# A change to a kernel

A Trainium2 kernel in raw Bass. Each change is traced through the code before it is run; then its result is given, and at the end why.

## The inputs

From the reference program:

~~~python
kernel_name = 'mk_gnn_ffn_d4_gnn_r8_af9ec4'
~~~

The reference program's inputs, by name, type and shape:

~~~text
x: float32 [384, 512]
src: int32 [6144]
dst: int32 [6144]
L0_gnn_Wv: float32 [512, 512]
L0_gnn_bv: float32 [512]
L0_gnn_Ww: float32 [1024, 1024]
L0_gnn_bw: float32 [1024]
L0_gnn_Wa: float32 [128, 1]
L0_gnn_ba: float32 [1]
L0_gnn_gamma: float32 [512]
L0_gnn_beta: float32 [512]
L1_gnn_W0: float32 [512, 512]
L1_gnn_b0: float32 [512]
L1_gnn_W1: float32 [512, 512]
L1_gnn_b1: float32 [512]
L1_gnn_W2: float32 [512, 512]
L1_gnn_b2: float32 [512]
L1_gnn_gn_weight: float32 [512]
L1_gnn_gn_bias: float32 [512]
L1_gnn_gn_mean_scale: float32 [512]
L1_ffn_w_up: float32 [256, 512]
L1_ffn_w_down: float32 [512, 256]
L2_gnn_W: float32 [512, 512]
L2_gnn_b: float32 [512]
L2_ffn_w_gating: float32 [512, 6]
L2_ffn_gamma: float32 [512]
L2_ffn_w1: float32 [6, 512, 256]
L2_ffn_w2: float32 [6, 256, 512]
L3_gnn_W_self: float32 [512, 512]
L3_gnn_W_neigh: float32 [512, 512]
L3_gnn_bias: float32 [512]
L3_gnn_gamma: float32 [512]
L3_gnn_beta: float32 [512]
L3_ffn_gate_w: float32 [64, 512]
L3_ffn_gate_b: float32 [64]
L3_ffn_w1: float32 [64, 512, 256]
L3_ffn_w3: float32 [64, 512, 256]
L3_ffn_w2: float32 [64, 256, 512]
~~~

## The kernel

This version passes the check below. Parts that the changes do not touch are left out, as marked.

~~~python
from contextlib import ExitStack
import concourse.bass as bass
from concourse import mybir
N = 384
D = 512
E = 6144
P = 128
NT = N // P
KD = D // P
ET = E // P
H = 8
HD = D // H
HW = 2 * HD
HV = HD + 1
F1 = 256
E2, F2 = 6, 256
E3, F3 = 64, 256
# ... lines 18 to 20 left out
EPS = 1e-5
NEG = -3.0e38
NEG_FLOOR = -1.0e37
# ... lines 24 to 34 stand in the diff
NOV = 8
OVER = 32
NTILE = E3 // 2 + NOV // 4
# ... lines 38 to 52 left out
AX = mybir.AxisListType.X
def build(nc, a, out):
    ctx = ExitStack()
    with ctx:
# ... lines 57 to 59 left out
        def S(name):
            if name not in sems:
                sems[name] = ctx.enter_context(nc.semaphore(name))
            return sems[name]
        tab_src = nc.dram_tensor("tab_src", (N, ROW), f32, kind="Internal").ap()
        tab_dst = nc.dram_tensor("tab_dst", (N, ROW), f32, kind="Internal").ap()
        score = nc.dram_tensor("score", (N * N, H), f32, kind="Internal").ap()
        tok_tab = nc.dram_tensor("tok_tab", (TOK, D), f32, kind="Internal").ap()
        slot_tab = nc.dram_tensor("slot_tab", (N * E3, 4), i32, kind="Internal").ap()
        pick_out = nc.dram_tensor("pick_out", (N * K3, D), f32, kind="Internal").ap()
        with nc.sbuf_tensor("R1", [P, 18432], f32) as R1:
# ... lines 71 to 73 left out
        with nc.sbuf_tensor("R2", [P, 18688], f32) as R2:
# ... lines 75 to 78 left out
        WK = R1[:, 15360:18432]
# ... lines 80 to 88 left out
        identb = sb("identb", P, bf16)
# ... lines 90 to 93 left out
        iota_h = sb("iota_h", N, f16)
# ... lines 95 to 107 left out
        xT = xT_s[:, :].rearrange("p (k n) -> p k n", k=KD)
        cnt = cnt_s[:, :].rearrange("p (t n) -> p t n", t=NT)
        cntI = cntI_s[:, :].rearrange("p (t n) -> p t n", t=NT)
        src_i, dst_i, row_i = (e_i[:, j * ET:(j + 1) * ET] for j in range(3))
        src_f, dst_f, key_f, dup_f = (e_f[:, j * ET:(j + 1) * ET] for j in range(4))
        src_h, dst_h = e_h[:, 0:ET], e_h[:, ET:2 * ET]
        w_e3 = w_e[:, :].rearrange("p (t h) -> p t h", h=H)
        rec4 = rec[:, :].rearrange("p (t k c) -> p t k c", t=NT, k=K3)
        def r1(o, n, **kw):
            return R1[:, o:o + n]
        Ww = r1(0, 8192).rearrange("p (c n) -> p c n", c=8)
        Wv = r1(8192, 2048).rearrange("p (k n) -> p k n", k=KD)
# ... lines 120 to 127 stand in the diff
        mtf = [r1(3072 * j, 3072) for j in range(NT)]
        half_max = R2[:, 1024:2560]
        pT = [xT_s[:, 512 * j:512 * j + 512] for j in range(3)] + [r1(10240 + 512 * j, 512) for j in range(15)]
        wbuf = [r1(3072 * j, 3072) for j in range(5)] + [R2[:, 7680 + 3072 * j:10752 + 3072 * j] for j in range(3)] + [own[:, 0:3072] for own in late]
        w13 = [w[:, 0:2048].rearrange("p (k n) -> p k n", k=KD) for w in wbuf]
        w2e = [w[:, 2048:3072].rearrange("p (c n) -> p c n", c=2) for w in wbuf]
        L1W = R2[:, 0:6144].rearrange("p (l k n) -> p l k n", l=3, k=KD)
        F2W2 = R2[:, 0:6144].rearrange("p (e c n) -> p e c n", e=E2, c=2)
        F2W1 = R2[:, 6144:12288].rearrange("p (e k n) -> p e k n", e=E2, k=KD)
        L2W = R2[:, 12288:14336].rearrange("p (k n) -> p k n", k=KD)
# ... lines 138 to 141 left out
        V = [R2[:, o:o + H * HV].rearrange("p (h c) -> p h c", c=HV) for o in (B0, B0 + H * HV, B0 + 5120)]
        wu = R2[:, B0 + 1536:B0 + 2560]
        wd = R2[:, B0 + 2560:B0 + 3584]
        bvr = R2[:, B0 + 3584:B0 + 4096]
        g0r = R2[:, B0 + 4096:B0 + 4608]
        b0r = R2[:, B0 + 4608:B0 + 5120]
        bwr = R2[:, B0 + 5120:B0 + 6144]
        oh = R2[:, 0:768].bitcast(bf16).rearrange("p (b s n) -> p b s n", b=2, s=2)
        war = R2[:, 768:896]
        bar = R2[:, 896:897]
# ... lines 152 to 162 left out
        hmid = [R2[:, 3584 + F3 * j:3584 + F3 * j + F3] for j in range(2)]
# ... lines 164 to 183 left out
        tok_w4 = tok_w[:, :].rearrange("p (t e c) -> p t e c", t=NT, e=E3)
# ... lines 185 to 204 left out
        pb = [ctx.enter_context(nc.psum_tensor(f"bank{j}", [P, 512], f32)) for j in range(8)]
        pbh = [b[:, :].bitcast(bf16) for b in pb]
# ... lines 207 to 215 left out
        def V_(name, n):
            if name not in small:
                small[name] = sm[:, used[0]:used[0] + n]
                used[0] += n
                assert used[0] <= 1536
            return small[name]
# ... lines 222 to 224 left out
        def rest(eng, one_expert, before=None, after=None):
# ... lines 226 to 237 left out
        def _(sp):
            sp.dma_start(x3, xin.rearrange(tiles, p=P)).then_inc(S("x_loaded"), 16)
            sp.dma_start(src_i, srcd.rearrange("(p t) -> p t", p=P)).then_inc(S("edges_loaded"), 16)
            sp.dma_start(dst_i, dstd.rearrange("(p t) -> p t", p=P)).then_inc(S("edges_loaded"), 16)
            ww = a["L0_Ww"].rearrange("(c p) n -> p c n", p=P)
            for row, name in ((war, "L0_Wa"), (bar, "L0_ba")):
# ... lines 244 to 246 left out
            sp.dma_start(bwr, a["L0_bw"].partition_broadcast(P)).then_inc(S("Ww_loaded_dst"), 16)
            for t in range(NT):
                sp.wait_ge(S("src_rows_ready"), 2 * t + 2)
# ... lines 250 to 256 stand in the diff
                sp.dma_start(row, a[name].partition_broadcast(P)).then_inc(S("Wv_loaded"), 16)
            sp.dma_start(wu.rearrange("p (k n) -> p k n", k=KD), a["L1_wu"].rearrange(chunks, p=P)).then_inc(S("bit_w_loaded"), 16)
            sp.dma_start(wd.rearrange("p (k n) -> p k n", k=2), a["L1_wd"].rearrange(chunks, p=P)).then_inc(S("bit_w_loaded"), 16)
            sp.wait_ge(S("consts_ready"), 1)
            spare = tok_tab[0:2 * P, :].rearrange("(p c) (j d) -> p c j d", c=2, d=P)[:, 1]
            sp.dma_start(spare, ident[:, None, :].to_broadcast([P, D // P, P])).then_inc(S("tokens_stored"), 16)
# ... lines 263 to 266 left out
            sp.wait_ge(S("V_ready"), NT)
            for j in range(2):
                sp.wait_ge(S(f"scores_stored{j}"), 8 * ET)
            own = score[0:N * P, :].rearrange("(p n) h -> p n h", p=P)
            sp.dma_start(mt[0][:, 0:N // 2], own[:, 0:N // 2]).then_inc(S("half_back"), 16)
            sp.dma_start(mt[0][:, N // 2:N], own[:, N // 2:N]).then_inc(S("read_back0"), 16)
            for i in range(1, NT):
                sp.dma_start(mt[i], score[N * P * i:N * P * (i + 1), :].rearrange("(p n) h -> p n h", p=P)).then_inc(S(f"read_back{i}"), 16)
            for j, name in enumerate(("L2_b", "L3_bias", "L3_gamma", "L3_beta")):
                sp.dma_start(rows[:, D * j:D * j + D], a[name].partition_broadcast(P)).then_inc(S("rows_loaded"), 16)
# ... lines 277 to 297 left out
            for t in range(NT):
                sp.wait_ge(S("xn_ready"), nth("8", t + 1))
                own = tok_tab[0:2 * P, :].rearrange("(p c) d -> p c d", c=2)[:, 0, :] if t == 0 else tok_tab[P + P * t:2 * P + P * t, :]
                sp.dma_start(own, xn3[:, t]).then_inc(S("tokens_stored"), 16)
# ... lines 302 to 311 left out
            for e in range(E3, E3 + NOV):
                over_e = sp.value_load(over_id[0:1, e - E3:e - E3 + 1], min_val=0, max_val=E3 - 1)
                sp.wait_ge(S("y_psum"), tile_of(e - NWB) + 1)
                sp.dma_start(wbuf[e % NWB], a["L3_w"][bass.ds(over_e, 1)].rearrange("e p n -> p (e n)")).then_inc(S(f"expert_w{e % NWB}"), 16)
            def load_rest(sp, s, e, nth_):
                sp.wait_ge(S("rest_turn"), nth_)
                sp.dma_start(rest_rec[:, :], slot_tab.rearrange("(s p e) c -> s p e c", s=NT, p=P)[s, :, bass.ds(e, 1), :]).then_inc(S("rest_loaded"), 16)
                sp.dma_start(wbuf[0], a["L3_w"][bass.ds(e, 1)].rearrange("e p n -> p (e n)")).then_inc(S("rest_loaded"), 16)
# ... lines 320 to 325 left out
        def _(pool):
            done = [0]
            def step(ins):
# ... lines 329 to 358 left out
            step(pool.memset(V_("zero", 1), 0.0))
            step(pool.memset(V_("minus_round", 1), -ROUND))
            step(pool.memset(V_("plus_round", 1), ROUND))
            step(pool.iota(rec4[:, 0, :, 0], pattern=[[0, K3]], base=0, channel_multiplier=2))
            step(pool.iota(rec4[:, 1:NT, :, 0], pattern=[[P, NT - 1], [0, K3]], base=2 * P, channel_multiplier=1))
            pool.iota(rec4[:, :, :, 1], pattern=[[P * K3, NT], [1, K3]], base=0, channel_multiplier=K3).then_inc(S("consts_ready"), 1)
            pool.memset(ga[NGF - 1], NEG).then_inc(S("no_token_ready"), 1)
            pool.wait_ge(S("no_token_ready"), 5)
            fill = score.rearrange("n h -> (n h)").rearrange("(q p c) -> q p c", p=P, c=1024)
            for q in range(9):
# ... lines 369 to 386 stand in the diff
                pool.wait_ge(S("w_ready"), t + 1)
                if t >= 2:
                    pool.wait_ge(S(f"scores_stored{t % 2}"), 16 * (t // 2))
                pool.indirect_dma_start(out=score[:, :], out_offset=bass.IndirectOffsetOnAxis(ap=row_i[:, t:t + 1], axis=0),
                                        in_=w_e3[:, t, :], in_offset=None, bounds_check=N * N - 1,
                                        oob_is_err=False).then_inc(S(f"scores_stored{t % 2}"), 16)
            for t in range(NEARLY):
                gather_src(t)
            pool.wait_ge(S("dst_rows_stored"), 16 * NT)
            for t in range(4):
# ... lines 397 to 411 stand in the diff
            pool.wait_ge(S("tokens_stored"), 16 * (NT + 1))
            def gather_tokens(i):
# ... lines 414 to 420 left out
                pool.indirect_dma_start(out=xg[j], out_offset=None, in_=tok_tab[:, :],
                                        in_offset=bass.IndirectOffsetOnAxis(ap=slot_tok[:, i:i + 1], axis=0),
# ... lines 423 to 439 left out
            def move_rest(pool, s, e, nth_):
                pool.wait_ge(S("rest_loaded"), nth_ * 32)
                hold(0)
                pool.indirect_dma_start(out=xg[0], out_offset=None, in_=tok_tab[:, :],
                                        in_offset=bass.IndirectOffsetOnAxis(ap=rest_rec[:, 0:1], axis=0),
                                        bounds_check=TOK - 1, oob_is_err=False).then_inc(S("rest_gathered"), 16)
                pool.wait_ge(S("rest_combined"), nth_)
# ... lines 447 to 449 left out
        def _(pe):
# ... lines 451 to 455 left out
            def project(t, bank, lhsT, rhs, cols_=slice(0, 512), chunks_=range(KD)):
                for k in chunks_:
                    last = pe.matmul(pb[bank][:, cols_], lhsT[:, k, P * t:P * t + P], rhs[:, k, :],
                                     start=(k == chunks_[0]), stop=(k == chunks_[-1]))
                return last
# ... lines 461 to 474 left out
            for t in range(NT):
# ... lines 476 to 478 left out
                for half in range(2):
                    if t:
                        pe.wait_ge(S("src_half_ready"), 2 * (t - 1) + half + 1)
                    project(t, 3 + half, xT, Ww[:, 0:4, D * half:D * half + D]).then_inc(S("src_rows_psum"), 1)
                    if t == 0:
                        if half == 0:
                            pe.wait_ge(S("edge_idx_ready"), 1)
                        keys(half)
            pe.wait_ge(S("Ww_loaded_dst"), 32)
            for t in range(NT):
                for half in range(2):
                    if t:
                        pe.wait_ge(S("dst_half_ready"), 2 * (t - 1) + half + 1)
# ... lines 492 to 511 stand in the diff
            for t in range(NT):
                for s in range(NT):
# ... lines 514 to 520 stand in the diff
                pe.wait_ge(S("shifted_ready"), NT * i + c + 1)
                for half in range(2):
                    u = 2 * (NT * i + c) + half
                    if u >= 2:
                        pe.wait_ge(S("probs_ready"), u - 1)
                    for j in range(4):
                        last = pe.transpose(pb[u % 2][:, P * j:P * j + P], mt[i][:, P * c:P * c + P, 4 * half + j], ident[:, :])
                    last.then_inc(S("scoresT_psum"), 1)
            def attend(i, c):
                pe.wait_ge(S("probs_ready"), 2 * (NT * i + c) + 2)
                if i == NT - 1 and c == 0:
                    pe.wait_ge(S("half_sc_ready"), 1)
# ... lines 533 to 547 left out
            for l in range(3):
                pe.wait_ge(S(f"L1W{l}_loaded"), 16)
                if l == 0:
                    for t in range(NT):
                        pe.wait_ge(S("xT_ready"), nth("3", t + 1))
                        project(t, 3 + t, xT, L1W[:, l]).then_inc(S("hw_psum"), 1)
# ... lines 554 to 606 left out
            for t in range(NT):
                pe.wait_ge(S("xT_ready"), nth("5", t + 1))
                project(t, 3 + t, xT, L2W).then_inc(S("graph5_psum"), 1)
# ... lines 610 to 703 left out
            def find_slots(i):
# ... lines 705 to 710 left out
                for e, part in parts(i):
                    for t in range(NT):
                        own = tok_w4[:, t, e, :] if e < E3 else over_tw4[:, t, e - E3, :]
# ... lines 714 to 751 left out
            def down(i):
# ... lines 753 to 755 left out
                else:
                    pe.wait_ge(S("place_used"), 1)
# ... lines 758 to 770 left out
            def combine(i):
                pe.wait_ge(S("spread_ready"), i + 1)
                pe.wait_ge(S("y_low_ready"), i + 1)
                for t in range(NT):
                    for c in range(2):
                        last = pe.matmul(pb[t][:, :], spread[i % NSM][:, P * t:P * t + P], y_part[i % 2][c], start=(i == 0 and c == 0), stop=False, skip_group_check=True)
# ... lines 777 to 779 left out
            find_part(1, 0, 1, F3).then_inc(S("slots_psum"), 1)
            pick_first_tokens()
            pe.wait_ge(S("slot_onehot"), 4 * NT)
            pe.wait_ge(S("early_codes"), 2)
# ... lines 784 to 790 stand in the diff
            find_part(2, 1, 4, F3 + 8).then_inc(S("slots_psum"), 1)
            transpose_tokens(1)
            find_slots(3)
# ... lines 794 to 809 left out
            def multiply_rest(pe, s, e, nth_):
                pe.wait_ge(S("rest_gathered"), nth_ * 16)
                for k in range(KD):
                    last = pe.transpose(pb[3][:, P * k:P * k + P], xg[0][:, P * k:P * k + P], ident[:, :])
                last.then_inc(S("rest_psum"), 1)
                pe.wait_ge(S("rest_evacuated"), nth_ * 4 - 3)
# ... lines 816 to 822 stand in the diff
                pe.wait_ge(S("rest_evacuated"), nth_ * 4 - 1)
                for c in range(2):
# ... lines 825 to 831 stand in the diff
            rest(pe, multiply_rest)
        @block.scalar
        def _(act_):
            def copy_T(norm, t):
                act_.wait_ge(S("xT_psum"), nth(norm, t + 1))
                act_.activation(xT[:, :, P * t:P * t + P], pb[t][:, :].rearrange("p (k n) -> p k n", k=KD), ACT.Copy).then_inc(S("xT_ready"), 1)
# ... lines 838 to 848 left out
            def row_root(t):
                roots((V_("rstd", 3)[:, t:t + 1], V_("mv", 6)[:, 2 * t + 1:2 * t + 2], LN_EPS))
# ... lines 851 to 855 left out
                copy_T("1", t)
            for t in range(NT):
# ... lines 858 to 864 stand in the diff
                    act_.activation(own, own, ACT.Copy, accum_out=w_e3[:, t, h:h + 1]).then_inc(S("heads_summed"), 1)
            for u in range(2 * NT * NT):
# ... lines 867 to 870 left out
                act_.activation(ye[:, t], ye[:, t], ACT.Exp).then_inc(S("yexp_ready"), 1)
            dv = V_("dis", 3), V_("dinv", 3), dinv_bc[:, :]
# ... lines 873 to 879 stand in the diff
            for t in range(NT):
                copy_T("3", t)
            for l in range(3):
                act_.wait_ge(S("hw_psum"), NT * l + 2)
                act_.activation(xws[:, 1, :], pb[4][:, :], ACT.Copy, scale=V_("dinv", 3)[:, 1:2]).then_inc(S("hw1_ready"), 1)
# ... lines 885 to 894 left out
            def take_convolved(t):
                act_.wait_ge(S("h_out_psum"), t + 1)
                act_.activation(x3[:, t, :], pb[3 + t][:, :], ACT.Copy).then_inc(S("x_ready"), 1)
# ... lines 898 to 911 left out
            for t in range(NT):
                act_.activation(xws[:, t, :], b2r, ACT.Copy, scale=V_("dis", 3)[:, t:t + 1]).then_inc(S("bias5_ready"), 1)
# ... lines 914 to 961 left out
            act_.activation(xeT[0], pb[3][:, :].rearrange("p (k n) -> p k n", k=KD), ACT.Copy).then_inc(S("xeT_ready"), 1)
            def copy_hT(i):
# ... lines 964 to 966 left out
                act_.activation(hT[i % 2], pb[6][:, 0:F3].rearrange("p (c n) -> p c n", c=2), ACT.Copy).then_inc(S("hT8_ready"), 1)
# ... lines 968 to 995 left out
        def _(dve):
            issued = [0]
            def go(ins):
                issued[0] += 1
                return ins.then_inc(S("dve_step"), 1)
# ... lines 1001 to 1005 left out
            def bc(ap, shape):
                return ap.to_broadcast(shape)
            ts, tt, stt = dve.tensor_scalar, dve.tensor_tensor, dve.scalar_tensor_tensor
            st = V_("st", 18).rearrange("p (t c) -> p t c", t=NT)
            mv = V_("mv", 6).rearrange("p (t c) -> p t c", t=NT)
            rstd = V_("rstd", 3)
# ... lines 1012 to 1024 left out
            def add_norm(scr):
                def add(t):
                    settle_but(0)
                    stt(x3[:, t, :], scr[:, t, :], rstd[:, t:t + 1], x3[:, t, :], ALU.mult, ALU.add).then_inc(S("x_ready"), 1)
                return add
            def layernorm(src, dst, norm=None, produce=None, produced=None, part=slice(0, D)):
# ... lines 1031 to 1041 left out
                for step in range(NT + 1):
                    t = step - 1
                    if step < NT:
                        dve.wait_ge(S("root_ready"), first_root + step + 1)
# ... lines 1046 to 1061 left out
            def tile_norm(dst, src, t):
                dve.wait_ge(S("root_ready"), asked[0])
                one(dve.reciprocal(rstd[:, t:t + 1], rstd[:, t:t + 1]))
                ts(dst[:, t, :], src[:, t, :], mv[:, t, 0:1], rstd[:, t:t + 1], ALU.subtract, ALU.mult).then_inc(S("xn_ready"), 1)
# ... lines 1066 to 1079 left out
            dve.engine_nop().then_inc(S("edge_idx_ready"), 1)
            dve.wait_ge(S("rows0_loaded"), 32)
            waL, waR = V_("waL", P), V_("waR", P)
# ... lines 1083 to 1085 left out
            heads = "p (h c) -> p h c"
            waL3 = bc(waL[:, None, :], [P, H // 2, P])
            def linear_part(row, half, ready, bias=None):
                own, o = lsc[:, D * half:D * half + D].rearrange(heads, h=H // 2), 2 * D + H // 2 * half
                share = row[:, o:o + H // 2]
                one(tt(own, row[:, D * half:D * half + D].rearrange(heads, h=H // 2), waL3, ALU.mult))
                if bias is None:
                    ins = dve.tensor_reduce(share, own, AX, ALU.add)
                else:
                    one(dve.tensor_reduce(share, own, AX, ALU.add))
                    ins = ts(share, share, bias, None, ALU.add)
                ins.then_inc(ready, 1)
            dup_scr, dup0_f = dup_s, V_("dup0_f", ET // 4)
            def seek_duplicates(g):
# ... lines 1100 to 1107 left out
                if g:
                    go(stt(dup_scr[:, P:2 * P], pb[7 - g % 2][:, 3 * P:4 * P], key_f[:, t:t + 1], ones,
                           ALU.is_equal, ALU.mult, accum_out=dup0_f[:, g:g + 1]))
# ... lines 1111 to 1113 left out
                stt(row_i[:, t:t + 4], dup_f[:, t:t + 4], 262144.0, key_f[:, t:t + 4], ALU.mult, ALU.add).then_inc(S("dup_used"), 1)
                dve.wait_ge(S("dup_used"), g + 1)
            for t in range(NT):
                for half in range(2):
                    dve.wait_ge(S("src_half_ready"), 2 * t + half + 1)
                    linear_part(ab[t], half, S("src_rows_ready"))
# ... lines 1120 to 1164 stand in the diff
            dve.wait_ge(S("onehot_used"), ET)
            for s in range(NT):
                go(dve.tensor_copy(cnt[:, s, :], pb[s][:, 0:N]))
# ... lines 1168 to 1170 left out
            go(dve.tensor_reduce(outdeg, cnt, AX, ALU.add))
# ... lines 1172 to 1174 left out
            settle()
            dve.engine_nop().then_inc(S("cnt_ready"), 1)
            for t in range(NT):
# ... lines 1178 to 1185 stand in the diff
                m = nmax[:, H * i:H * i + H]
                if i == 0:
                    dve.wait_ge(S("half_back"), 16)
# ... lines 1189 to 1198 left out
                for c in range(NT):
                    part = mt[i][:, P * c:P * c + P, :]
                    tt(part, part, bc(m[:, None, :], [P, P, H]), ALU.add).then_inc(S("shifted_ready"), 1)
# ... lines 1202 to 1211 left out
            ts(half_sc[:, 2:4], wsc, -0.5, None, ALU.mult).then_inc(S("half_sc_ready"), 1)
# ... lines 1213 to 1215 left out
            def take_attended(t):
                dve.wait_ge(S("attended_psum"), t + 1)
                own = [pb[2 + 2 * t + j][:, 0:4 * HV].rearrange("p (h c) -> p h c", c=HV) for j in range(2)]
# ... lines 1219 to 1250 left out
            go(stt(first, xn3[:, :, 64:112], 0.5, bc(fall48[:, None, :], [P, NT, 48]), ALU.is_gt, ALU.mult))
            go(ts(mark, xn3[:, :, 0], 0.5, None, ALU.is_gt))
            go(ts(flags[:, :, 1:3], xn3[:, :, 39:41], 0.5, None, ALU.is_gt))
            go(ts(V_("rstd_1", 3), rstd, 1.0, None, ALU.add))
# ... lines 1255 to 1261 stand in the diff
            idx_i = V_("idx_i", 9).bitcast(i32)
            go(ts(idx_i, far, -1.0, 16.0, ALU.mult, ALU.add))
            go(tt(shr, shr, both, ALU.subtract))
# ... lines 1265 to 1309 left out
            def shift(l, k):
                dve.wait_ge(S("relu_ready"), KD * l + k + 1)
                stt(nshift[:, k:k + 1], gsum[:, k:k + 1], -1.0 / N, bcol[5][:, k:k + 1], ALU.mult, ALU.mult).then_inc(S("shift_ready"), 1)
            def graph_norm(l, k):
# ... lines 1314 to 1318 left out
                ts(xT[:, k, :], gT[:, k, :], m, add, ALU.mult, ALU.add).then_inc(S("hT_ready"), 1)
            one(dve.reciprocal(dinv_bc[:, :], dinv_bc[:, :]))
            def quantise_weights(j, w):
# ... lines 1322 to 1325 left out
                dve.engine_nop().then_inc(S("wq_ready"), 1)
# ... lines 1327 to 1473 left out
            other, own = bc(g3[:, :, None, :], [P, NT, G3, G3]), bc(g3[:, :, :, None], [P, NT, G3, G3])
# ... lines 1475 to 1497 left out
            def onehots(i):
                if i >= NOH:
                    dve.wait_ge(S("slots_psum"), i - NOH + 1)
                for e, part in parts(i):
                    for t in range(NT):
                        if e < E3:
                            ts(slot_oh[i % NOH][:, t, part], iota_h[:, 1:CAP + 1], place1[:, t, e:e + 1], None, ALU.is_equal).then_inc(S("slot_onehot"), 1)
                        else:
                            ts(slot_oh[i % NOH][:, t, part], iota_h[:, CAP + 1:CAP + OVER + 1], over_place3[:, t, e - E3:e - E3 + 1], None, ALU.is_equal).then_inc(S("slot_onehot"), 1)
            def take_slots(i):
# ... lines 1508 to 1511 left out
                dve.tensor_reduce(slot_f[:, 2 * i + 1:2 * i + 2], v[:, 1:4], AX, ALU.add).then_inc(S("slot_ready"), 1)
# ... lines 1513 to 1517 left out
            def gate_hidden(i):
# ... lines 1519 to 1521 left out
                tt(hmid[i % 2], act[i % 2], pb[4 + i % 2][:, F3:2 * F3], ALU.mult).then_inc(S("hmid_ready"), 1)
            def spread_slots(i):
# ... lines 1524 to 1526 left out
                ts(spread[i % NSM], iota_m[:, :], slot_f[:, 2 * i:2 * i + 1], None, ALU.is_equal).then_inc(S("spread_ready"), 1)
            def split_result(i):
                dve.wait_ge(S("y_high_ready"), i + 1)
                stt(y_part[i % 2][1], pb[7][:, :], slot_f[:, 2 * i + 1:2 * i + 2], y_part[i % 2][0].bitcast(f32), ALU.mult, ALU.subtract).then_inc(S("y_low_ready"), 1)
# ... lines 1531 to 1566 left out
            def take_code(i):
                dve.wait_ge(S("slots_psum"), i)
                ts(slot_tok[:, i:i + 1], pb[6][:, F3:F3 + 1], float(TOK), None, ALU.add).then_inc(S("early_codes"), 1)
                dve.tensor_copy(slot_f[:, 2 * i:2 * i + 1], pb[6][:, F3:F3 + 1]).then_inc(S("early_codes"), 1)
            onehots(1)
            for e, part in parts(0):
                for t in range(NT):
                    ts(first_oh[:, t, part], iota_h[:, 1:CAP + 1], place1[:, t, e:e + 1], None, ALU.is_equal).then_inc(S("first_onehot"), 1)
            take_code(1)
            onehots(2)
            dve.tensor_copy(load_s[:, :], pb[7][:, E3 * NT:E3 * NT + E3]).then_inc(S("place_used"), 1)
            dve.wait_ge(S("place_used"), 1)
            one(tt(WK[:, 1088:1280], WK[:, 1088:1280], WK[:, 0:192], ALU.mult))
            wsum = V_("wsum", 3)
            one(dve.tensor_reduce(wsum, selw, AX, ALU.add))
# ... lines 1582 to 1585 left out
            take_code(2)
            part3 = "p (t e) -> p t e"
            w_left = WK[:, 1952:2144].rearrange(part3, t=NT)
# ... lines 1589 to 1595 stand in the diff
            go(dve.tensor_copy(idx8f, smi[:, 0:24]))
            dve.wait_ge(S("first_onehot"), 2 * NT)
            dve.tensor_copy(slot_oh[0], first_oh).then_inc(S("slot_onehot"), 2 * NT)
            onehots(3)
            dve.wait_ge(S("slots_psum"), 3)
            dve.tensor_copy(slot_f[:, 0:1], pb[6][:, F3:F3 + 1]).then_inc(S("slot_ready"), 1)
            dve.tensor_reduce(slot_f[:, 1:2], pb[6][:, F3 + 1:F3 + 4], AX, ALU.add).then_inc(S("slot_ready"), 2)
            dve.tensor_reduce(slot_f[:, 3:4], pb[6][:, F3 + 4:F3 + 7], AX, ALU.add).then_inc(S("slot_ready"), 3)
            dve.tensor_reduce(slot_f[:, 5:6], pb[6][:, F3 + 8:F3 + 11], AX, ALU.add).then_inc(S("slot_ready"), 3)
# ... lines 1605 to 1623 left out
            def find_picks():
# ... lines 1625 to 1636 left out
                for t in range(NT):
                    for k in range(K3):
                        c = K3 * t + k
                        go(stt(scr8[:, k, :], iota64[:, :], idx8f[:, c:c + 1], place[:, t, :], ALU.is_equal, ALU.mult, accum_out=pick_row_f[:, c:c + 1]))
                        go(stt(mine[:, k, :], iota64[:, :], idx8f[:, c:c + 1], selw[:, t, :], ALU.is_equal, ALU.mult, accum_out=recf[:, t, k, 2:3]))
# ... lines 1642 to 1644 left out
            def gate_rest(dve, s, e, nth_):
                dve.wait_ge(S("rest_loaded"), nth_ * 32)
                dve.tensor_copy(rest_tok, rest_rec[:, 0:1]).then_inc(S("rest_named"), 1)
                dve.wait_ge(S("rest_named"), 2 * nth_ - 1)
                ts(rest_code, rest_tok, -float(TOK), None, ALU.add).then_inc(S("rest_named"), 1)
# ... lines 1650 to 1656 stand in the diff
                tt(x3[:, t, :], x3[:, t, :], pb[t][:, :], ALU.add).then_inc(S("x_ready"), 1)
def kernel(x, src, dst, **w):
    import numpy as np
# ... lines 1660 to 1684 left out
    ins = {k: nc.dram_tensor(k, v.shape, mybir.dt.from_np(v.dtype), kind="ExternalInput").ap() for k, v in arrays.items()}
# ... lines 1686 to 1689 left out
~~~

## The check

Each version is built for the chip and then run in the instruction-level simulator with its race detector on. The run must end, and the outputs must be finite and agree with the reference within bounds. A version can fail by a data race, a semaphore race, a deadlock, NaN or inf, wrong values, a read of memory that it has not written, or a refusal by the build. The simulator fills memory that was never written with NaN and refuses most reads of bytes that still belong to an earlier tile.

## Change 1, to the kernel above

~~~diff
--- before.py
+++ after.py
@@ -24,11 +24,14 @@
 ROUND = 1.5 * 2.0 ** 23
 SLOPE = 0.01
 ROW = 2 * D + H
-NGF = 18
-NEARLY = 16
+NGF = 15
+NEARLY = 13
+BY_PE = tuple(range(7, ET, 8))
+BY_DMA = tuple(t for t in range(ET) if t not in BY_PE)
+NDMA = len(BY_DMA)
+LEAD = 6
 DUP_TABLE, DUP_EARLY = 2, 5
 NGD = 6
-V_FROM = 4
 NWB = 11
 TOK = 512
 CAP = 64
@@ -120,8 +123,10 @@
         dup_s = R2[:, 1024:1536].bitcast(bf16)
         prod = [R2[:, 1536:2560], r1(ROW * NGD, 1024)]
         lsc = prod[0]
-        ab = [R2[:, 2560 + ROW * j:2560 + ROW * j + ROW] for j in range(NT)]
-        ga = [r1(10240 + ROW * j, ROW) for j in range(7)] + [R2[:, 12288 + ROW * j:12288 + ROW * j + ROW] for j in range(6)]
+        ab = [R2[:, 2560 + ROW * j:2560 + ROW * j + ROW] for j in range(NT)] + [R2[:, 15384 + ROW * j:15384 + ROW * j + ROW] for j in range(NT)]
+        oh_pe = R2[:, 5656:6040].bitcast(bf16).rearrange("p (s n) -> p s n", s=2)
+        nodes_oh = r1(17464, 768).rearrange("p (s t e) -> p s t e", s=2, t=NT)
+        ga = [r1(10240 + ROW * j, ROW) for j in range(7)] + [R2[:, 12288 + ROW * j:12288 + ROW * j + ROW] for j in range(3)]
         ga += [late[0][:, ROW * j:ROW * j + ROW] for j in range(3)] + [late[1][:, ROW * j:ROW * j + ROW] for j in range(2)]
         gd = [r1(ROW * j, ROW) for j in range(NGD)]
         mt = [r1(3072 * j, 3072).rearrange("p (n h) -> p n h", h=H) for j in range(NT)]
@@ -250,7 +255,7 @@
                 sp.dma_start(tab_src[P * t:P * t + P, :], ab[t]).then_inc(S("src_rows_stored"), 16)
             for t in range(NT):
                 sp.wait_ge(S("dst_rows_ready"), 2 * t + 2)
-                sp.dma_start(tab_dst[P * t:P * t + P, :], ab[t]).then_inc(S("dst_rows_stored"), 16)
+                sp.dma_start(tab_dst[P * t:P * t + P, :], ab[NT + t]).then_inc(S("dst_rows_stored"), 16)
             sp.wait_ge(S("rows_added"), 3)
             sp.dma_start(Wv, a["L0_Wv"].rearrange(chunks, p=P)).then_inc(S("Wv_loaded"), 16)
             for row, name in ((bvr, "L0_bv"), (g0r, "L0_gamma"), (b0r, "L0_beta")):
@@ -369,18 +374,18 @@
                 pool.dma_start(fill[q], ga[NGF - 1][:, 0:1024]).then_inc(S("score_filled"), 16)
             pool.wait_ge(S("edge_idx_ready"), 1)
             pool.wait_ge(S("src_rows_stored"), 16 * NT)
-            def gather_src(t):
-                j = t % NGF
-                if t == NGF - 1:
+            def gather_src(u):
+                j, t = u % NGF, BY_DMA[u]
+                if u == NGF - 1:
                     pool.wait_ge(S("score_filled"), 16 * 9)
-                if t >= NGF:
-                    pool.wait_ge(S("rows_added"), t - NGD + 1)
+                if u >= NGF:
+                    pool.wait_ge(S("rows_added"), BY_DMA[u - NGD] + 1)
                 pool.indirect_dma_start(out=ga[j], out_offset=None, in_=tab_src[:, :],
-                                        in_offset=bass.IndirectOffsetOnAxis(ap=src_i[:, t:t + 1], axis=0)).then_inc(S("first_src_rows") if t < NEARLY else S("next_src_rows") if t < NGF else S(f"edge_rows{t % NGD}"), 16)
-            def gather_dst(t):
-                j = t % NGD
-                if t >= NGD:
-                    pool.wait_ge(S("rows_added"), t - NGD + 1)
+                                        in_offset=bass.IndirectOffsetOnAxis(ap=src_i[:, t:t + 1], axis=0)).then_inc(S("first_src_rows") if u < NEARLY else S("next_src_rows") if u < NGF else S(f"edge_rows{u % NGD}"), 16)
+            def gather_dst(u):
+                j, t = u % NGD, BY_DMA[u]
+                if u >= NGD:
+                    pool.wait_ge(S("rows_added"), BY_DMA[u - NGD] + 1)
                 pool.indirect_dma_start(out=gd[j], out_offset=None, in_=tab_dst[:, :],
                                         in_offset=bass.IndirectOffsetOnAxis(ap=dst_i[:, t:t + 1], axis=0)).then_inc(S(f"edge_rows{j}"), 16)
             def scatter_score(t):
@@ -397,15 +402,18 @@
                 gather_dst(t)
             for t in range(NEARLY, NGF):
                 gather_src(t)
-            for t in range(ET):
-                if t + 4 < ET:
-                    gather_dst(t + 4)
-                if NGF <= t + 4 < ET:
-                    gather_src(t + 4)
-                if t >= 2:
-                    scatter_score(t - 2)
-            scatter_score(ET - 2)
-            scatter_score(ET - 1)
+            scattered = 0
+            for u in range(NDMA):
+                if u + 4 < NDMA:
+                    gather_dst(u + 4)
+                if NGF <= u + 4 < NDMA:
+                    gather_src(u + 4)
+                while scattered <= BY_DMA[u] - 2:
+                    scatter_score(scattered)
+                    scattered += 1
+            while scattered < ET:
+                scatter_score(scattered)
+                scattered += 1
             pool.wait_ge(S("x_ready"), NT * 6)
             for j in range(1, NXG):
                 step(pool.memset(xg[j], 0.0))
@@ -492,20 +500,56 @@
                     project(t, (5, 0)[half], xT, Ww[:, 4:8, D * half:D * half + D]).then_inc(S("dst_rows_psum"), 1)
             for g in range(DUP_TABLE, DUP_EARLY):
                 keys(g)
+            pe.wait_ge(S("src_rows_ready"), 2 * NT)
+            pe.wait_ge(S("dst_rows_ready"), 2 * NT)
+            def turn_onehots(t):
+                i = BY_PE.index(t)
+                pe.wait_ge(S("pe_onehot_ready"), i + 1)
+                for b in range(2):
+                    for s in range(NT):
+                        last = pe.transpose(pbh[5][:, P * (NT * b + s):P * (NT * b + s) + P], oh_pe[:, b, P * s:P * s + P], identb[:, :])
+                last.then_inc(S("pe_onehot_turned"), 1)
+            def take_rows(t, share):
+                i = BY_PE.index(t)
+                if share == 0:
+                    pe.wait_ge(S("nodes_onehot"), i + 1)
+                    if i:
+                        pe.wait_ge(S("w_ready"), BY_PE[i - 1] + 1)
+                b, s = share // NT, share % NT
+                own = nodes_oh[:, b, s, :]
+                for half in range(2):
+                    last = pe.matmul(pb[3 + half][:, :], own, ab[share][:, D * half:D * half + D], start=(share == 0), stop=(share == 2 * NT - 1))
+                last = pe.matmul(pb[0][:, 400:400 + H], own, ab[share][:, 2 * D:ROW], start=(share == 0), stop=(share == 2 * NT - 1), skip_group_check=True)
+                if share == 2 * NT - 1:
+                    last.then_inc(S("edge_rows_psum"), 1)
+            def project_v(v):
+                pe.wait_ge(S("Wv_loaded"), 64)
+                project(v, 5, xT, Wv).then_inc(S("V_psum"), 1)
             pe.wait_ge(S("src_half_ready"), 2 * NT)
             pe.wait_ge(S("dst_half_ready"), 2 * NT)
             for e in range(ET):
                 if e % 4 == 0 and e // 4 >= DUP_EARLY:
                     keys(e // 4)
-                if e % 4 == 2 and V_FROM <= e // 4 < V_FROM + NT:
-                    v = e // 4 - V_FROM
-                    if v == 0:
-                        pe.wait_ge(S("Wv_loaded"), 64)
-                    project(v, 3 + v, xT, Wv).then_inc(S("V_psum"), 1)
-                pe.wait_ge(S("onehot_ready"), e + 1)
+                ahead = [t for t in BY_PE if 0 <= t - e <= LEAD]
+                if ahead:
+                    step = LEAD - (ahead[0] - e)
+                    if step == 0:
+                        i = BY_PE.index(ahead[0])
+                        if 2 <= i < 2 + NT:
+                            pe.wait_ge(S("V_ready"), i - 1)
+                        turn_onehots(ahead[0])
+                    elif step <= 2 * NT and ahead[0] != e:
+                        take_rows(ahead[0], step - 1)
+                        if step == LEAD - 1:
+                            take_rows(ahead[0], step)
+                elif e // 8 in range(1, 1 + NT):
+                    project_v(e // 8 - 1)
+                own = oh_pe if e in BY_PE else oh[:, e % 2]
+                if e not in BY_PE:
+                    pe.wait_ge(S("onehot_ready"), e + 1)
                 for s in range(NT):
-                    last = pe.matmul(pb[s][:, 0:N], oh[:, e % 2, 0, P * s:P * s + P], oh[:, e % 2, 1, :],
-                                     start=(e == 0), stop=(e == ET - 1))
+                    last = pe.matmul(pb[s][:, 0:N], own[:, 0, P * s:P * s + P], own[:, 1, :],
+                                     start=(e == 0), stop=(e == ET - 1), skip_group_check=True)
                 last.then_inc(S("onehot_used"), 1)
             pe.wait_ge(S("cnt_ready"), 1)
             pe.wait_ge(S("dup_used"), 12)
@@ -514,7 +558,7 @@
                     pe.matmul(pb[6][:, t:t + 1], cnt[:, s, P * t:P * t + P], ones[:, 0:1], start=(s == 0), stop=(s == NT - 1))
             for s in range(NT):
                 pe.matmul(pb[7][:, 0:N], ones[:, :], cnt[:, s, :], start=(s == 0), stop=(s == NT - 1))
-            pe.wait_ge(S("bit_abs_ready"), 2)
+            pe.wait_ge(S("cnt_ready"), 3)
             pe.matmul(pb[6][:, 8:10], ones[:, :], V_("wabs", 2), start=True, stop=True).then_inc(S("deg_neigh_psum"), 1)
             pe.wait_ge(S("V_ready"), NT)
             def transpose_scores(i, c):
@@ -784,7 +828,7 @@
             find_part(2, 0, 1, F3).then_inc(S("slots_psum"), 1)
             up(0)
             pe.wait_ge(S("early_codes"), 4)
-            pe.wait_ge(S("weights_split"), 1)
+            pe.wait_ge(S("place_used"), 2)
             pe.wait_ge(S("slot_onehot"), 6 * NT)
             find_part(0, 0, 4, F3)
             find_part(1, 1, 4, F3 + 4)
@@ -816,7 +860,7 @@
                 for k in range(KD):
                     last = pe.matmul(pb[4][:, :], xeT[0][:, k, :], w13[0][:, k, :], start=(k == 0), stop=(k == KD - 1))
                 last.then_inc(S("rest_psum"), 1)
-                pe.wait_ge(S("rest_hmid"), nth_)
+                pe.wait_ge(S("rest_spread"), nth_ * 2)
                 for c in range(2):
                     last = pe.transpose(pb[6][:, P * c:P * c + P], hmid[0][:, P * c:P * c + P], ident[:, :])
                 last.then_inc(S("rest_psum"), 1)
@@ -825,7 +869,6 @@
                     last = pe.matmul(pb[7][:, :], hT[0][:, c, :], w2e[0][:, c, :], start=(c == 0), stop=(c == 1))
                 last.then_inc(S("rest_psum"), 1)
                 pe.wait_ge(S("rest_evacuated"), nth_ * 4)
-                pe.wait_ge(S("rest_spread"), nth_)
                 for t in range(NT):
                     last = pe.matmul(pb[t][:, :], rest_oh[:, P * t:P * t + P], rest_y, start=False, stop=True, skip_group_check=True)
                 last.then_inc(S("rest_combined"), 1)
@@ -858,7 +901,12 @@
                 for half in range(2):
                     act_.wait_ge(S("src_rows_psum"), 2 * t + half + 1)
                     act_.activation(ab[t][:, D * half:D * half + D], pb[3 + half][:, :], ACT.Copy).then_inc(S("src_half_ready"), 1)
+            def turn_back(i):
+                act_.wait_ge(S("pe_onehot_turned"), i + 1)
+                act_.activation(r1(17464, 768), pbh[5][:, 0:2 * N], ACT.Copy).then_inc(S("nodes_onehot"), 1)
             for t in range(ET):
+                if t + LEAD in BY_PE:
+                    turn_back(BY_PE.index(t + LEAD))
                 act_.wait_ge(S("prod_ready"), t + 1)
                 for h in range(H):
                     own = prod[t % 2][:, P * h:P * h + P]
@@ -873,7 +921,7 @@
             roots(*((v, v, 1.0) for v in dv))
             row_roots()
             row_roots()
-            act_.wait_ge(S("shifter_in_ready"), 1)
+            act_.wait_ge(S("half_sc_ready"), 2)
             for t in range(NT):
                 act_.activation(x3[:, t, :], x3[:, t, :], ACT.Identity, scale=V_("rstd_1", 3)[:, t:t + 1], bias=V_("nmr", 3)[:, t:t + 1]).then_inc(S("shifter_added"), 1)
             row_roots()
@@ -1120,45 +1168,63 @@
                     if t == 0:
                         seek_duplicates(half)
             for t in range(NT):
-                dve.wait_ge(S("src_rows_stored"), 16 * NT)
                 dve.wait_ge(S("Ww_loaded_dst"), 32)
                 for half in range(2):
                     dve.wait_ge(S("dst_rows_psum"), 2 * t + half + 1)
-                    tt(ab[t][:, D * half:D * half + D], pb[(5, 0)[half]][:, :], bwr[:, D * half:D * half + D], ALU.add).then_inc(S("dst_half_ready"), 1)
+                    tt(ab[NT + t][:, D * half:D * half + D], pb[(5, 0)[half]][:, :], bwr[:, D * half:D * half + D], ALU.add).then_inc(S("dst_half_ready"), 1)
                     dve.wait_ge(S("dst_half_ready"), 2 * t + half + 1)
-                    linear_part(ab[t], half, S("dst_rows_ready"), bar)
+                    linear_part(ab[NT + t], half, S("dst_rows_ready"), bar)
             wabs = V_("wabs", 2)
             for g in range(DUP_TABLE, DUP_EARLY):
                 seek_duplicates(g)
             def add_linear(t):
                 dve.wait_ge(S("heads_summed"), H * (t + 1))
-                tt(w_e3[:, t, :], w_e3[:, t, :], ga[t % NGF][:, 2 * D:ROW], ALU.add).then_inc(S("w_ready"), 1)
+                share = pb[0][:, 400:400 + H] if t in BY_PE else ga[BY_DMA.index(t) % NGF][:, 2 * D:ROW]
+                tt(w_e3[:, t, :], w_e3[:, t, :], share, ALU.add).then_inc(S("w_ready"), 1)
+            def onehots_for(o, t, ready):
+                go(ts(o[:, 0, :], iota_h[:, :], src_f[:, t:t + 1], None, ALU.is_equal))
+                ts(o[:, 1, :], iota_h[:, :], dst_f[:, t:t + 1], None, ALU.is_equal).then_inc(ready, 1)
             for t in range(ET):
                 if t >= 2:
                     dve.wait_ge(S("onehot_used"), t - 1)
-                go(ts(oh[:, t % 2, 0, :], iota_h[:, :], src_f[:, t:t + 1], None, ALU.is_equal))
-                ts(oh[:, t % 2, 1, :], iota_h[:, :], dst_f[:, t:t + 1], None, ALU.is_equal).then_inc(S("onehot_ready"), 1)
+                if t in BY_PE:
+                    dve.engine_nop().then_inc(S("onehot_ready"), 1)
+                else:
+                    onehots_for(oh[:, t % 2], t, S("onehot_ready"))
+                if t + LEAD in BY_PE:
+                    i = BY_PE.index(t + LEAD)
+                    if i:
+                        dve.wait_ge(S("onehot_used"), BY_PE[i - 1] + 1)
+                    onehots_for(oh_pe, t + LEAD, S("pe_onehot_ready"))
                 settle()
                 if t % 4 == 0 and t // 4 >= DUP_EARLY:
                     seek_duplicates(t // 4)
-                if t % 4 == 3 and V_FROM <= t // 4 < V_FROM + NT:
-                    v = t // 4 - V_FROM
+                if t % 8 == 1 and 1 <= t // 8 < 1 + NT:
+                    v = t // 8 - 1
                     dve.wait_ge(S("Wv_loaded"), 64)
                     dve.wait_ge(S("V_psum"), v + 1)
                     go(dve.tensor_copy(V[v][:, :, HD], ones[:, 0:H]))
-                    tt(V[v][:, :, 0:HD], pb[3 + v][:, :].rearrange(heads, h=H), bvr.rearrange(heads, h=H), ALU.add).then_inc(S("V_ready"), 1)
-                j = t % NGF
-                if t == 0:
-                    dve.wait_ge(S("first_src_rows"), 16 * NEARLY)
-                if t == NEARLY:
-                    dve.wait_ge(S("next_src_rows"), 16 * (NGF - NEARLY))
-                dve.wait_ge(S(f"edge_rows{t % NGD}"), 16 * sum(1 if e < NGF else 2 for e in range(t % NGD, t + 1, NGD)))
-                tt(ga[j], ga[j], gd[t % NGD], ALU.add).then_inc(S("rows_added"), 1)
-                dve.wait_ge(S("rows_added"), t + 1)
+                    tt(V[v][:, :, 0:HD], pb[5][:, :].rearrange(heads, h=H), bvr.rearrange(heads, h=H), ALU.add).then_inc(S("V_ready"), 1)
                 if t >= 2:
                     dve.wait_ge(S("heads_summed"), H * (t - 1))
-                stt(prod[t % 2].rearrange(heads, h=H), ga[j][:, 0:2 * D].rearrange(heads, h=H), 0.0, bc(waR[:, None, :], [P, H, P]),
-                    ALU.max, ALU.mult).then_inc(S("prod_ready"), 1)
+                waR3 = bc(waR[:, None, :], [P, H, P])
+                if t in BY_PE:
+                    dve.wait_ge(S("edge_rows_psum"), BY_PE.index(t) + 1)
+                    for half, ready in enumerate(("rows_added", "prod_ready")):
+                        stt(prod[t % 2][:, D * half:D * half + D].rearrange(heads, h=H // 2), pb[3 + half][:, :].rearrange(heads, h=H // 2), 0.0,
+                            waR3[:, 0:H // 2], ALU.max, ALU.mult).then_inc(S(ready), 1)
+                else:
+                    u = BY_DMA.index(t)
+                    j = u % NGF
+                    if u == 0:
+                        dve.wait_ge(S("first_src_rows"), 16 * NEARLY)
+                    if u == NEARLY:
+                        dve.wait_ge(S("next_src_rows"), 16 * (NGF - NEARLY))
+                    dve.wait_ge(S(f"edge_rows{u % NGD}"), 16 * sum(1 if e < NGF else 2 for e in range(u % NGD, u + 1, NGD)))
+                    tt(ga[j], ga[j], gd[u % NGD], ALU.add).then_inc(S("rows_added"), 1)
+                    dve.wait_ge(S("rows_added"), t + 1)
+                    stt(prod[t % 2].rearrange(heads, h=H), ga[j][:, 0:2 * D].rearrange(heads, h=H), 0.0, waR3,
+                        ALU.max, ALU.mult).then_inc(S("prod_ready"), 1)
                 if t:
                     add_linear(t - 1)
             add_linear(ET - 1)
@@ -1178,8 +1244,8 @@
                 go(ts(xn3[:, t, :], xn3[:, t, :], 1.0, None, ALU.subtract))
                 go(tt(x3[:, t, :], x3[:, t, :], b0r, ALU.add))
             dve.wait_ge(S("bit_w_loaded"), 32)
-            dve.tensor_reduce(wabs[:, 0:1], wu, AX, ALU.add, apply_absolute_value=True).then_inc(S("bit_abs_ready"), 1)
-            dve.tensor_reduce(wabs[:, 1:2], wd, AX, ALU.add, apply_absolute_value=True).then_inc(S("bit_abs_ready"), 1)
+            dve.tensor_reduce(wabs[:, 0:1], wu, AX, ALU.add, apply_absolute_value=True).then_inc(S("cnt_ready"), 1)
+            dve.tensor_reduce(wabs[:, 1:2], wd, AX, ALU.add, apply_absolute_value=True).then_inc(S("cnt_ready"), 1)
             nmax = V_("nmax", 24)
             dis, dinv, wsc, half_sc = V_("dis", 3), V_("dinv", 3), V_("wsc", 2), V_("half_sc", 4)
             def row_max(i):
@@ -1255,7 +1321,7 @@
             settle()
             far = V_("far", 9)
             go(dve.tensor_reduce(far, V_("first", 144).rearrange("p (c i) -> p c i", i=16), AX, ALU.max))
-            stt(V_("nmr", 3), mv[:, :, 0], -1.0, rstd, ALU.mult, ALU.mult).then_inc(S("shifter_in_ready"), 1)
+            stt(V_("nmr", 3), mv[:, :, 0], -1.0, rstd, ALU.mult, ALU.mult).then_inc(S("half_sc_ready"), 1)
             go(tt(both, shl, shr, ALU.mult))
             settle()
             idx = V_("idx", 9)
@@ -1589,7 +1655,7 @@
             one(dve.tensor_copy(tok_w4[:, :, :, 1], selw[:, :, :]))
             one(tt(w_left, selw[:, :, :], tok_w4[:, :, :, 1], ALU.subtract))
             one(dve.tensor_copy(tok_w4[:, :, :, 2], w_left))
-            tt(tok_w4[:, :, :, 3], w_left, tok_w4[:, :, :, 2], ALU.subtract).then_inc(S("weights_split"), 1)
+            tt(tok_w4[:, :, :, 3], w_left, tok_w4[:, :, :, 2], ALU.subtract).then_inc(S("place_used"), 1)
             for t in range(NT):
                 go(dve.max_index(smi[:, 8 * t:8 * t + 8], top8[:, 8 * t:8 * t + 8], masked[:, t, :]))
             settle()
@@ -1650,7 +1716,7 @@
                 dve.wait_ge(S("rest_named"), 2 * nth_)
                 ts(rest_oh, iota_m[:, :], rest_code, rest_rec[:, 2:3].bitcast(f32), ALU.is_equal, ALU.mult).then_inc(S("rest_spread"), 1)
                 dve.wait_ge(S("rest_evacuated"), nth_ * 4 - 2)
-                tt(hmid[0], act[0], pb[4][:, F3:2 * F3], ALU.mult).then_inc(S("rest_hmid"), 1)
+                tt(hmid[0], act[0], pb[4][:, F3:2 * F3], ALU.mult).then_inc(S("rest_spread"), 1)
             rest(dve, gate_rest, find_picks, lambda: dve.wait_ge(S("rest_combined"), E3 * NT))
             for t in range(NT):
                 dve.wait_ge(S("combined"), NTILE + t)
~~~

### Trace

1. The diff, hunk by hunk.
- Constants: NGF 18→15, NEARLY 16→13, new BY_PE, BY_DMA, NDMA and LEAD; V_FROM goes.
- Buffers: `ab` grows to 6 rows, `oh_pe` and `nodes_oh` are new, `ga` loses three slots.
- SP stores dst rows from `ab[NT + t]`.
- Pool gathers run over u with t = BY_DMA[u], and the scatter loop is rewritten.
- PE: `turn_onehots` (bank 5), `take_rows` (banks 3, 4 and 0 at 400:408), `project_v` (bank 5), and a new edge loop.
- PE waits renamed: `cnt_ready` 3, `place_used` 2, `rest_spread`.
- ACT: `turn_back` reads bank 5, and `half_sc_ready` 2 is a new wait.
- DVE: dst rows go to `ab[NT + t]`, `add_linear` reads bank 0, and there is a new one-hot loop, V evacuation from bank 5, and products from banks 3 and 4.
- DVE increments are renamed to match.

2. Sizes. BY_PE is 7, 15, 23, 31, 39, 47, so NDMA = 42. ROW = 1032. `ga` has 7 + 3 + 3 + 2 = 15 slots. R2 slots run 12288 to 15384, and `ab[3..5]` run 15384 to 18480, inside 18688. `ab[0..2]` end at 5656. `oh_pe` takes 384 words to 6040 and holds 768 bf16 values. `nodes_oh` takes 17464 to 18232, while the R1 `ga` slots end at 10240 + 7224 = 17464. These named views do not overlap each other.

3. Does removing the DVE wait on `src_rows_stored` expose the src rows? DVE now writes `ab[3..5]`, while SP stores `ab[0..2]`. The targets differ, so the lost wait protects nothing here. PE reads `ab` only after `src_rows_ready` and `dst_rows_ready` both reach 6, which covers the last linear shares.

4. Gathers. For u = 15, t = 17; slot 0 was last used by u = 0. The wait is `rows_added >= BY_DMA[9] + 1` = 11, since BY_DMA[9] = 10. `rows_added` is incremented once per edge, by the first half on a PE edge, so the count matches t + 1. DVE orders u = 0's product before this: at t = 10 it has waited for `rows_added` 10 and for head sums on earlier products. For u = 6, t = 6, the gd wait is BY_DMA[0] + 1 = 1, which the add of edge 0 provides. For u = 41, t = 46; slot 5 was last used by BY_DMA[35] = 40, and the wait is 41. The gd reuse closes.

5. Scatters. At u = 7, t = 8, the loop runs through scatter 6. At u = 41 it runs through 44, and the tail emits 45, 46 and 47. All 48 appear, so the 384-per-semaphore count SP waits for (8·48) is reached: 24 scatters × 16.

6. PE schedule for edge 7. At e = 1 the step is 0, so the turn is issued; at e = 2 share 0; e = 3, 4, 5 give shares 1, 2, 3; e = 6 gives shares 4 and 5. At e = 7 nothing is taken. DVE made `oh_pe` at t = 1, and ACT copies its transpose out of bank 5 at its t = 1. DVE at 7 waits for `edge_rows_psum` 1, so the pipeline has no cycle here. `oh_pe` is rewritten at t = 9 after `onehot_used >= 8`, which orders PE's last count read of it.

7. In the edge loop bank 5 has two users: one-hot transposes and V projections. Trips: e = 7 has `ahead = [7]`. At e = 8, 15 − 8 = 7 exceeds LEAD, so `ahead` is empty and `e // 8 in range(1, 1 + NT)` holds. PE issues `project_v(0)` into `pb[5][:, 0:512]` and increments `V_psum`. ACT's earlier read of edge 7's transpose is finished, because `take_rows` waited for `nodes_onehot` 1.

8. At e = 9, `ahead = [15]`, step = 0 and i = 1. Is V[0] read out before the bank is overwritten? The guard is `if 2 <= i < 2 + NT: pe.wait_ge(S("V_ready"), i - 1)`, which does not apply to i = 1. The only remaining wait is `pe.wait_ge(S("pe_onehot_ready"), i + 1)`, value 2. PE then writes six bf16 transposes of 128 columns into bank 5, covering fp32 columns 0 to 383.

9. Can `pe_onehot_ready` imply that V[0] has been read? In DVE's t = 9 trip, `onehots_for(oh_pe, t + LEAD, S("pe_onehot_ready"))` comes first. Only afterwards come `settle()`, the wait on `V_psum` 1 and `tt(V[v][:, :, 0:HD], pb[5][:, :]...)`, which increments `V_ready`. The semaphore value PE needs is produced before the read of bank 5. The previous count's wait, `onehot_ready` 9, comes from t = 8 and is earlier still. Nothing orders PE's write after DVE's read.

10. Later trips: e = 16 projects v = 1, and e = 17 has i = 2, which waits only for `V_ready` 1 although this projection is consumed at count 2. At e = 24 v = 2 is projected, and e = 25 has i = 3 waiting for 2 where 3 marks consumption. At i = 4 the wait is 3, which is too late to help. All three evacuations are unprotected, always by one turn. They overlap the same bytes, so this does not depend on treating a whole bank as the unit.

11. Bank 0. Counts accumulate in `pb[0][:, 0:N]` with start only at e = 0, while `take_rows` at e = 2 uses `start=(share == 0)` on 400:408 of the same bank. The Trainium skill on PSUM says a first matmul clears written bits over the full 2 KiB bank in the touched quadrants. The next count matmul would therefore overwrite earlier counts, and `skip_group_check=True` does not alter the bits. This threatens `cnt` for source rows 0 to 127, a value error seen only later.

12. Also in bank 0, `add_linear(7)` runs in DVE trip 8, after `onehot_ready` 9 released PE's count 8. PE writes columns 0:384 while DVE reads 400:408, unordered. The PSUM page calls any TensorE write against a VectorE read in one bank and quadrant a collision, with disjoint columns included.

13. Renames. `cnt_ready` 3 needs the engine_nop plus two reductions. `place_used` 2 needs the load copy, awaited by DVE, then the weights split. `half_sc_ready` 2 follows the first increment on DVE, and PE's wait for 1 is met by that first one, by program order of the producers. `rest_spread` goes to 2·nth, with both increments from in-order DVE. The visible uses count correctly; left-out lines may hold other users.

14. Ranking. The bank 5 overwrite of V[0] at e = 9 is met first with the same bytes and no ordering edge. The bank 0 collision begins at trip 8 and is of the same class. The cleared bits would show only as values at the end. The forecast is that the race detector reports an unordered PSUM access before any output comparison.

Verdict before the run: it fails with a data race (chance of passing: 4 in 100).

### Result

The version failed with a data race.

~~~text
PsumBankConflict: PSUM bank conflict (core 0): DVE READ(bank0) and the earlier PE WRITE(bank0) both use PSUM bank 0, partitions 0-31, and nothing orders them: the earlier instruction is PE instruction #153 and engine DVE is only synchronized with PE instructions through #145.
Prior Instruction I-1577 :  PE Matmult wait:S[onehot_ready]>=9 out=[dt.float32@bank0_set:[[512, 128], [1, 384]]] in=[dt.bfloat16@R2_set+384:[[37376, 128], [1, 384]], dt.bfloat16@R2_set:[[37376, 128], [1, 128]]] start_tensor_calc=False stop_tensor_calc=False tile_size=(128, 128) tile_position=(0, 0) 
Current Instruction I-5926 : DVE TensorTensor wait:S[heads_summed]>=64 out=[dt.float32@late1_set+2872:[[3200, 128], [1, 8]]] in=[dt.float32@late1_set+2872:[[3200, 128], [1, 8]], dt.float32@bank0_set+400:[[512, 128], [1, 8]]] op=AluOpType.add  update:S[w_ready]++1
~~~

## Trying a fix

Step 12: `heads_summed>=64` marks `add_linear(7)` reading `bank0+400`; the PE write behind `onehot_ready>=9` is edge 8's count, columns 0:384. The shares must leave bank 0, which also cures step 11. Bank 5 needs `w_ready` guards, plus the `V_ready` count from steps 8 to 10.

~~~diff
--- before.py
+++ after.py
@@ -506,4 +506,6 @@
                 i = BY_PE.index(t)
                 pe.wait_ge(S("pe_onehot_ready"), i + 1)
+                if i:
+                    pe.wait_ge(S("w_ready"), BY_PE[i - 1] + 1)
                 for b in range(2):
                     for s in range(NT):
@@ -520,8 +522,9 @@
                 for half in range(2):
                     last = pe.matmul(pb[3 + half][:, :], own, ab[share][:, D * half:D * half + D], start=(share == 0), stop=(share == 2 * NT - 1))
-                last = pe.matmul(pb[0][:, 400:400 + H], own, ab[share][:, 2 * D:ROW], start=(share == 0), stop=(share == 2 * NT - 1), skip_group_check=True)
+                last = pe.matmul(pb[5][:, 400:400 + H], own, ab[share][:, 2 * D:ROW], start=(share == 0), stop=(share == 2 * NT - 1), skip_group_check=True)
                 if share == 2 * NT - 1:
                     last.then_inc(S("edge_rows_psum"), 1)
             def project_v(v):
+                pe.wait_ge(S("w_ready"), BY_PE[v] + 1)
                 pe.wait_ge(S("Wv_loaded"), 64)
                 project(v, 5, xT, Wv).then_inc(S("V_psum"), 1)
@@ -536,6 +539,6 @@
                     if step == 0:
                         i = BY_PE.index(ahead[0])
-                        if 2 <= i < 2 + NT:
-                            pe.wait_ge(S("V_ready"), i - 1)
+                        if 1 <= i < 1 + NT:
+                            pe.wait_ge(S("V_ready"), i)
                         turn_onehots(ahead[0])
                     elif step <= 2 * NT and ahead[0] != e:
@@ -1180,5 +1183,5 @@
             def add_linear(t):
                 dve.wait_ge(S("heads_summed"), H * (t + 1))
-                share = pb[0][:, 400:400 + H] if t in BY_PE else ga[BY_DMA.index(t) % NGF][:, 2 * D:ROW]
+                share = pb[5][:, 400:400 + H] if t in BY_PE else ga[BY_DMA.index(t) % NGF][:, 2 * D:ROW]
                 tt(w_e3[:, t, :], w_e3[:, t, :], share, ALU.add).then_inc(S("w_ready"), 1)
             def onehots_for(o, t, ready):
~~~

Counts keep bank 0 alone. In bank 5, `nodes_onehot` precedes the shares, and `w_ready` 8, 16, 24 precede the V projections. `V_ready` 1, 2, 3 come in DVE trips 9, 17, 25, which need PE only through edges 7, 15, 23 and the projections at 8, 16, 24, so no cycle appears. The main risk is a hidden fault in left-out lines, such as another user of moved memory. Chance of passing: 82 in 100.

The patched version passed the check.

The run confirms that the share in bank 5, with the added waits, passes; the patched version was not run on a chip. It cures the fault. Given up is overlap: PE's turns from i = 1 and the three V projections now wait for `w_ready`, so for the head sums too. The wait in `take_rows` becomes redundant. Projecting V into `pb[4]`, with its readers ordered, would keep the share and V apart. No hunk was tested alone.

## Why change 1 failed

The rule is the PSUM skill page's: two engines' accesses to one bank and quadrant need an order, even on disjoint columns. Before the change bank 0 held only counts in this loop, the linear part came from `ga` in SBUF, and V went to `pb[3 + v]`.

On a chip the fault is real wherever the two accesses overlap in time. The page reports an error status and mostly wrong data for colliding reads. By its rule on start flags, the share's `start=(share == 0)` in bank 0 would also clear the count's written bits, so earlier counts would be overwritten (not run). The move removes this too.

The trace in hindsight. The ranking named the wrong cause, but step 12 had found the reported pair.

Step 14 is false: "The bank 5 overwrite of V[0] at e = 9 is met first". The message names bank 0 in trip 8, one trip earlier.

The bank 5 race of steps 8 to 10 follows from the printed code but was not run alone. The patched version lacks it: V stays in bank 5 and the turn waits for `V_ready` i, for i = 1 to 3. Step 11's bit clearing was also not run alone, and is absent there because the share left bank 0.

Step 13 leaves possible users in left-out lines open. The patched version keeps those renames and passes, which settles them for the simulator only, and only on the paths that the run took.

To carry over. When a change puts a small result into the spare columns of a PSUM bank that another loop accumulates in, check two things for the whole bank and quadrant: that a reader on another engine is ordered against that loop's matmuls, the earlier ones and the later ones, and whether a start flag clears its written bits.
